# Two-layer masked graph attention with residual layer norm over 64 graphs

A Trainium2 kernel in raw Bass, and a series of changes to it. Each change is traced through the code, then its result is given.

The 64 graphs form 16 groups of four, and two groups form a pair; a unit `k = 4 * pair + u` is one layer of one group, with `u` 0 and 1 for layer 0 and `u` 2 and 3 for layer 1. Every engine runs the same `step` sequence from `run`: a prologue, a peeled first pair, a `Fori` over pairs 1 to 6, a peeled last pair and two closing steps. The tensor engine does transposes and three-term hi/lo matmuls into eight PSUM banks; the scalar engine makes hi parts, exponentials and normalized rows; the vector engine makes lo parts, masked scores, statistics and the residual; GpSimd multiplies by adjacency, builds the masks and applies the last affine; the sync engine moves data. Buffers such as `x_in`, `adj_in`, `c_sb` and `hT_hi` are doubled by group parity. Ordering between engines comes from semaphores whose counts only grow; in `step` most waits are computed from `pair`, `u` and `k`.

## The reference

~~~python
import numpy as np
import jax
import jax.numpy as jnp
def _softmax(x, axis=-1):
    return jax.nn.softmax(x, axis=axis)
def _gelu(x):
    return jax.nn.gelu(x, approximate=True)
def _silu(x):
    return jax.nn.silu(x)
def _sigmoid(x):
    return jax.nn.sigmoid(x)
def _layernorm(x, axis=-1, eps=1e-05):
    m = jnp.mean(x, axis=axis, keepdims=True)
    v = jnp.var(x, axis=axis, keepdims=True)
    return (x - m) / jnp.sqrt(v + eps)
def _scatter_add(tgt, idx, src, axis=0):
    return tgt.at[idx].add(src)
def _segment_sum(src, seg, n):
    return jax.ops.segment_sum(src, seg, n)
kernel_name = 'mk_adj_resnorm_d1_adj_r2_bd391c'
def setup_inputs(seed: int=0):
    np.random.seed(seed)
    _w = jnp.asarray
    def _rec_inputs():
        import jax
        import jax.numpy as jnp
        _gk = jax.random.key(seed)
        x = -0.0004039 + 1 * jax.random.normal(jax.random.fold_in(_gk, 1), (64, 128, 384), jnp.float32)
        _w = (1.0 + jnp.arange(128, dtype=jnp.float32)) ** (-0.5)
        _w = _w / _w.mean()
        _pij = jnp.clip(0.125 * _w[:, None] * _w[None, :], 0.0, 1.0)
        _a = jax.random.uniform(jax.random.fold_in(_gk, 2), (64, 128, 128)) < _pij
        _af = _a.astype(jnp.float32)
        adj = _af
        return (x, adj)
    x, adj = _rec_inputs()
    def _L0_gnn_setup():
        import jax, jax.numpy as jnp
        import numpy as np
        B, S, H, L = (32, 256, 384, 2)
        def _layer_norm(z, a, b, eps=0.001):
            mu = jnp.mean(z, axis=-1, keepdims=True)
            sigma = jnp.std(z, axis=-1, keepdims=True, ddof=1)
            return (z - mu) / (sigma + eps) * a + b
        key = jax.random.key(seed)
        ks = jax.random.split(key, 6)
        hidden_state = jax.random.normal(ks[0], (B, S, H), dtype=jnp.float32)
        adjacency_matrix = (jax.random.uniform(ks[1], (B, S, S)) < 0.2).astype(jnp.float32)
        W_left = 0.05 * jax.random.normal(ks[2], (L, H, H), dtype=jnp.float32)
        W_right = 0.05 * jax.random.normal(ks[3], (L, H, H), dtype=jnp.float32)
        W_lin = 0.05 * jax.random.normal(ks[4], (L, H, H), dtype=jnp.float32)
        b_lin = jnp.zeros((L, H), dtype=jnp.float32)
        ln_a = jnp.ones((L, H), dtype=jnp.float32)
        ln_b = jnp.zeros((L, H), dtype=jnp.float32)
        return {'hidden_state': hidden_state, 'adjacency_matrix': adjacency_matrix, 'W_left': W_left, 'W_right': W_right, 'W_lin': W_lin, 'b_lin': b_lin, 'ln_a': ln_a, 'ln_b': ln_b}
    _L0_gnn_all = _L0_gnn_setup()
    _L0_gnn_in = {k: v for k, v in _L0_gnn_all.items() if k in ('W_left', 'W_right', 'W_lin', 'b_lin', 'ln_a', 'ln_b')}
    del _L0_gnn_all
    return {'x': x, 'adj': adj, 'L0_gnn_W_left': _L0_gnn_in['W_left'], 'L0_gnn_W_right': _L0_gnn_in['W_right'], 'L0_gnn_W_lin': _L0_gnn_in['W_lin'], 'L0_gnn_b_lin': _L0_gnn_in['b_lin'], 'L0_gnn_ln_a': _L0_gnn_in['ln_a'], 'L0_gnn_ln_b': _L0_gnn_in['ln_b']}
def reference(x, adj, L0_gnn_W_left, L0_gnn_W_right, L0_gnn_W_lin, L0_gnn_b_lin, L0_gnn_ln_a, L0_gnn_ln_b):
    import jax
    import jax.numpy as jnp
    def _L0_gnn_ref(hidden_state, adjacency_matrix, W_left, W_right, W_lin, b_lin, ln_a, ln_b):
        import jax, jax.numpy as jnp
        import numpy as np
        B, S, H, L = (32, 256, 384, 2)
        def _layer_norm(z, a, b, eps=0.001):
            mu = jnp.mean(z, axis=-1, keepdims=True)
            sigma = jnp.std(z, axis=-1, keepdims=True, ddof=1)
            return (z - mu) / (sigma + eps) * a + b
        temper = float(np.sqrt(H))
        adj = adjacency_matrix
        adj_tri = jnp.triu(adj, k=1)
        diag_mask = jnp.triu(adj, k=0) - adj_tri
        h = hidden_state
        for l in range(L):
            m_left = jnp.einsum('bsh,oh->bso', h, W_left[l])
            m_right = jnp.einsum('bsh,oh->bso', h, W_right[l])
            u_left = jnp.einsum('bih,bjh->bij', h, m_left) / temper
            u_right = jnp.einsum('bih,bjh->bij', h, m_right) / temper
            u = u_left * adj_tri + u_left * diag_mask + u_right * jnp.swapaxes(adj_tri, 1, 2)
            delta_exp_u = jnp.exp(u) * adj
            attention = delta_exp_u / (jnp.sum(delta_exp_u, axis=2, keepdims=True) + 1e-10)
            h_lin = jnp.einsum('bsh,oh->bso', h, W_lin[l]) + b_lin[l]
            ctx = jnp.matmul(attention, h_lin)
            h = jax.nn.relu(_layer_norm(ctx, ln_a[l], ln_b[l]))
        return h
    x = _layernorm(x + _L0_gnn_ref(x, adj, L0_gnn_W_left, L0_gnn_W_right, L0_gnn_W_lin, L0_gnn_b_lin, L0_gnn_ln_a, L0_gnn_ln_b), axis=-1)
    return x
_drawn_inputs = setup_inputs
def setup_inputs(seed=0):
    import zlib
    import numpy as np
    out = dict(_drawn_inputs(seed))
    spreads = {'L0_gnn_b_lin': (0.0, 0.1), 'L0_gnn_ln_a': (1.0, 0.2), 'L0_gnn_ln_b': (0.0, 0.1)}
    factors = {}
    for name, (base, spread) in spreads.items():
        noise = np.random.default_rng([zlib.crc32(name.encode()), seed]).standard_normal(out[name].shape)
        drawn = base * np.exp(spread * noise) if base else spread * noise
        out[name] = jnp.asarray(drawn.astype(out[name].dtype))
    for name, factor in factors.items():
        out[name] = (out[name] * factor).astype(out[name].dtype)
    return out
~~~

## The kernel

This version passes the check below.

~~~python
from contextlib import ExitStack
from math import sqrt
import concourse.bass as bass
from concourse import mybir
ALU = mybir.AluOpType
ACT = mybir.ActivationFunctionType
F32 = mybir.dt.float32
F32R = mybir.dt.float32r
P = 128
def gnn_resnorm_kernel(nc, x, adj, w_left, w_right, w_lin, b_lin, ln_a, ln_b, out):
    B, S, H = x.shape
    L = w_left.shape[0]
    G = 4
    KC = H // P
    NO = 2 * KC
    PAIRS = B // G // 2
    HV = H + 2
    assert S == P and L == 2 and B % (2 * G) == 0
    SCALE = 1.0 / sqrt(H)
    BESSEL = sqrt(H / (H - 1))
    x_g = x.rearrange("(g q) s h -> g s q h", q=G)
    adj_g = adj.rearrange("(g q) s t -> g s q t", q=G)
    out_g = out.rearrange("(g q) s h -> g s q h", q=G)
    with ExitStack() as ctx:
        def sb(name, shape, dt=F32):
            return ctx.enter_context(nc.sbuf_tensor(name, shape, dt))
        def sem(name):
            return ctx.enter_context(nc.semaphore(name))
        w_hi = [[sb(f"w{d}{l}_hi", [P, KC, H], F32R) for d in "LR"] for l in range(L)]
        w_lo = [[sb(f"w{d}{l}_lo", [P, KC, H], F32R) for d in "LR"] for l in range(L)]
        wlin_hi = [sb(f"wlinT{l}_hi", [P, KC, H], F32R) for l in range(L)]
        wlin_lo = [sb(f"wlinT{l}_lo", [P, KC, H], F32R) for l in range(L)]
        hT_hi = [sb(f"hT_hi{i}", [P, KC, G, P], F32R) for i in range(2)]
        hT_lo = [sb(f"hT_lo{i}", [P, KC, G, P], F32R) for i in range(2)]
        n_hi = sb("n_hi", [P, KC, G, 2, P], F32R)
        n_lo = sb("n_lo", [P, KC, G, 2, P], F32R)
        v_hi = [sb(f"v_hi{i}", [P, G, HV], F32R) for i in range(2)]
        v_lo = [sb(f"v_lo{i}", [P, G, HV], F32R) for i in range(2)]
        e_hi = sb("e_hi", [P, G, P], F32R)
        e_lo = sb("e_lo", [P, G, P], F32R)
        um = sb("um", [P, 2, 2, 2, P])
        ex = sb("ex", [P, 2, 2, P])
        vb = sb("vb", [P, 2, H])
        h_full = sb("h_full", [P, 2, G * P])
        adjT = [sb(f"adjT{s}", [P, G, P]) for s in range(2)]
        mask = [sb(f"mask{s}", [P, G, 2, P]) for s in range(2)]
        adj_in = [sb(f"adj_in{s}", [P, G, P]) for s in range(2)]
        x_in = [sb(f"x_in{s}", [P, G, H]) for s in range(2)]
        x_res = sb("x_res", [P, G, H])
        c_sb = [sb(f"c_sb{i}", [P, G, HV]) for i in range(2)]
        y_out = sb("y_out", [P, G, H])
        b_bc = sb("b_bc", [P, L, H])
        a1_bc = sb("a1_bc", [P, H])
        b1_bc = sb("b1_bc", [P, H])
        a0_col = sb("a0_col", [P, KC])
        b0_col = sb("b0_col", [P, KC])
        ident = sb("ident", [P, P])
        side_of = sb("side_of", [P, 2, P])
        half = sb("half", [P, G])
        mhalf = sb("mhalf", [P, G])
        bn = sb("bn", [P, G, 6])
        mv = sb("mv", [P, G, 2])
        std = sb("std", [P, G])
        den = sb("den", [P, G])
        den2 = sb("den2", [P, G])
        gain = sb("gain", [P, G])
        shift = sb("shift", [P, G])
        fbn = sb("fbn", [P, G, 6])
        fmv = sb("fmv", [P, G, 2])
        fvar = sb("fvar", [P, G])
        rstd = sb("rstd", [P, G])
        def bank(name):
            return ctx.enter_context(nc.psum_tensor(name, [P, 512], F32))
        ps_v = [bank(f"ps_v{i}") for i in range(2)]
        ps_n = [bank(f"ps_n{i}") for i in range(2)]
        ps_u = [bank(f"ps_u{i}") for i in range(2)]
        ps_c = bank("ps_c")
        ps_t = bank("ps_t")
        d_x = [sem(f"d_x{s}") for s in range(2)]
        d_adj = [sem(f"d_adj{s}") for s in range(2)]
        d_xres = sem("d_xres")
        d_out = sem("d_out")
        d_w = [sem(f"d_w{i}") for i in range(3 * L)]
        d_small = sem("d_small")
        ident0 = sem("ident0")
        ident_ready = sem("ident_ready")
        dve_const = sem("dve_const")
        tri_ready = sem("tri_ready")
        pe_w = sem("pe_w")
        act_whi = sem("act_whi")
        dve_wlo = sem("dve_wlo")
        pe_t = sem("pe_t")
        pe_at = sem("pe_at")
        pe_v = sem("pe_v")
        pe_n = sem("pe_n")
        pe_u = sem("pe_u")
        pe_c = sem("pe_c")
        act_h = sem("act_h")
        act_thi = sem("act_thi")
        act_at = sem("act_at")
        act_vhi = sem("act_vhi")
        act_nhi = sem("act_nhi")
        act_exp = sem("act_exp")
        act_ehi = sem("act_ehi")
        act_c = sem("act_c")
        act_norm = sem("act_norm")
        dve_tlo = sem("dve_tlo")
        dve_vb = sem("dve_vb")
        dve_nlo = sem("dve_nlo")
        dve_um = sem("dve_um")
        dve_us = sem("dve_us")
        dve_bn = sem("dve_bn")
        dve_mv = sem("dve_mv")
        dve_den = sem("dve_den")
        dve_den2 = sem("dve_den2")
        dve_gain = sem("dve_gain")
        dve_shift = sem("dve_shift")
        dve_y = sem("dve_y")
        dve_fbn = sem("dve_fbn")
        dve_fmv = sem("dve_fmv")
        dve_fvar = sem("dve_fvar")
        dve_out = sem("dve_out")
        pool_vlo = sem("pool_vlo")
        pool_e = sem("pool_e")
        pool_elo = sem("pool_elo")
        pool_std = sem("pool_std")
        pool_rstd = sem("pool_rstd")
        pool_za = sem("pool_za")
        pool_z = sem("pool_z")
        pool_mask = sem("pool_mask")
        def need(eng, s, n):
            if not isinstance(n, int) or n > 0:
                eng.wait_ge(s, n)
        def run(eng, step):
            step(-1, 3, False, True, False, False)
            for u in range(4):
                step(0, u, True, True, u > 0, False)
            with eng.Fori(1, PAIRS - 1) as pair:
                for u in range(4):
                    step(pair, u, True, True, True, u < 2)
            for u in range(4):
                step(PAIRS - 1, u, True, u < 3, True, u < 2)
            step(PAIRS, 0, False, False, True, True)
            step(PAIRS, 1, False, False, False, True)
        block = ctx.enter_context(nc.Block())
        @block.sync
        def _(sp):
            w_src = [w_lin[0], w_left[0], w_right[0], w_lin[1], w_left[1], w_right[1]]
            stage = [c_sb[0][:, 0:3, 0:H], c_sb[1][:, 0:3, 0:H], y_out[:, 0:3, :], x_res[:, 0:3, :],
                     c_sb[1][:, 0:3, 0:H], y_out[:, 0:3, :]]
            def load_w(i):
                sp.dma_start(stage[i], w_src[i].rearrange("(c p) h -> p c h", p=P)).then_inc(d_w[i], 16)
            sp.dma_start(x_in[0][:, :, :], x_g[0]).then_inc(d_x[0], 16)
            load_w(0)
            load_w(1)
            load_w(2)
            sp.dma_start(adj_in[0][:, :, :], adj_g[0]).then_inc(d_adj[0], 16)
            sp.dma_start(b_bc[:, :, :], b_lin.rearrange("(o l) h -> o l h", o=1).to_broadcast([P, L, H]))\
                .then_inc(d_small, 16)
            with nc.allow_non_contiguous_dma(reason="384 words, once"):
                sp.dma_start(a0_col[:, :], ln_a[0].rearrange("(c p) -> p c", p=P)).then_inc(d_small, 16)
                sp.dma_start(b0_col[:, :], ln_b[0].rearrange("(c p) -> p c", p=P)).then_inc(d_small, 16)
            sp.dma_start(a1_bc[:, :], ln_a[1:2].to_broadcast([P, H])).then_inc(d_small, 16)
            sp.dma_start(b1_bc[:, :], ln_b[1:2].to_broadcast([P, H])).then_inc(d_small, 16)
            sp.dma_start(x_in[1][:, :, :], x_g[1]).then_inc(d_x[1], 16)
            sp.dma_start(adj_in[1][:, :, :], adj_g[1]).then_inc(d_adj[1], 16)
            load_w(3)
            sp.wait_ge(dve_wlo, 4)
            load_w(4)
            sp.wait_ge(dve_wlo, 5)
            load_w(5)
            def step(pair, u, this, after, before, before2):
                slot = u % 2
                if this and after and u == 0:
                    need(sp, pe_t, 3 * (4 * pair + 1))
                    sp.dma_start(x_in[0][:, :, :], x_g[2 * pair + 2]).then_inc(d_x[0], 16)
                    need(sp, pool_mask, 2 * (2 * pair + 1))
                    sp.dma_start(adj_in[0][:, :, :], adj_g[2 * pair + 2]).then_inc(d_adj[0], 16)
                pair_at = pair if isinstance(pair, int) else sp.snap(2 * pair)
                if before2:
                    need(sp, dve_y, 4 * (2 * (pair - 1) + slot + 1))
                if before2 and u == 0:
                    sp.dma_start(x_res[:, :, :], x_g[2 * pair - 1]).then_inc(d_xres, 16)
                if this and u == 1:
                    if isinstance(pair, int) and pair == 0:
                        sp.wait_ge(dve_wlo, 9)
                    sp.dma_start(x_res[:, :, :], x_g[2 * pair if isinstance(pair, int) else pair_at])\
                        .then_inc(d_xres, 16)
                if this and after and u == 0 or this and after and u == 1:
                    if u == 1:
                        need(sp, pe_t, 3 * (4 * pair + 2))
                        sp.dma_start(x_in[1][:, :, :], x_g[2 * pair + 3]).then_inc(d_x[1], 16)
                        need(sp, pool_mask, 2 * (2 * pair + 2))
                        sp.dma_start(adj_in[1][:, :, :], adj_g[2 * pair + 3]).then_inc(d_adj[1], 16)
                if before2:
                    need(sp, dve_out, 4 * (2 * (pair - 1) + slot + 1))
                    sp.dma_start(out_g[2 * (pair - 1) + slot], y_out[:, :, :]).then_inc(d_out, 16)
            def last_pair(pair, u, this, after, before, before2):
                if isinstance(pair, int) and pair == PAIRS - 1:
                    if u == 0:
                        step(pair, 0, False, False, before, before2)
                    elif u == 1:
                        sp.wait_ge(dve_y, 4 * (2 * (pair - 1) + 2))
                        sp.dma_start(x_res[:, :, :], x_g[2 * pair]).then_inc(d_xres, 16)
                        sp.wait_ge(dve_out, 4 * (2 * (pair - 1) + 2))
                        sp.dma_start(out_g[2 * (pair - 1) + 1], y_out[:, :, :]).then_inc(d_out, 16)
                else:
                    step(pair, u, this, after, before, before2)
            run(sp, last_pair)
            sp.wait_ge(d_out, 16 * 2 * PAIRS)
        @block.tensor
        def _(pe):
            def product3(dst, parts, first, last):
                s_hi, s_lo, m_hi, m_lo = parts
                nc.tensor.matmul(dst, s_hi, m_hi, start=first, stop=False)
                nc.tensor.matmul(dst, s_hi, m_lo, start=False, stop=False)
                return nc.tensor.matmul(dst, s_lo, m_hi, start=False, stop=last)
            def wlin_transposes(l, stage):
                pe.wait_ge(d_w[3 * l], 16)
                for c in range(KC):
                    if l > 0 or c > 0:
                        pe.wait_ge(dve_wlo, 5 * l + c)
                    for o in range(KC):
                        last = nc.tensor.transpose(ps_c[:, o * P:(o + 1) * P],
                                                   stage[:, o, c * P:(c + 1) * P], ident[:, :])
                    last.then_inc(pe_w, 1)
            def step(pair, u, this, after, before, before2):
                k = 4 * pair + u
                layer, hb = u // 2, u % 2
                pb = (u + 1) % 2
                first_unit = isinstance(pair, int) and k == 0
                def values(q):
                    if q == 0:
                        need(pe, dve_tlo, 3 * (k + 1))
                    need(pe, dve_vb, 4 * k + q - 1)
                    for c in range(KC):
                        last = product3(ps_v[q % 2][:, 0:H],
                                        (hT_hi[hb][:, c, q, :], hT_lo[hb][:, c, q, :],
                                         wlin_hi[layer][:, c, :], wlin_lo[layer][:, c, :]),
                                        c == 0, c == KC - 1)
                    last.then_inc(pe_v, 1)
                def projection(o):
                    ch, side = divmod(o, 2)
                    need(pe, dve_nlo, 6 * k + o - 1)
                    for c in range(KC):
                        last = product3(ps_n[o % 2][:, :],
                                        (w_hi[layer][side][:, c, ch * P:(ch + 1) * P],
                                         w_lo[layer][side][:, c, ch * P:(ch + 1) * P],
                                         hT_hi[hb][:, c, :, :], hT_lo[hb][:, c, :, :]),
                                        c == 0, c == KC - 1)
                    last.then_inc(pe_n, 1)
                def scores(q):
                    if q == 0:
                        need(pe, dve_nlo, 6 * (k + 1))
                    if q % 2 == 0:
                        need(pe, dve_um, 2 * (k - 1) + q // 2 + 1)
                    for c in range(KC):
                        last = product3(ps_u[q // 2][:, (q % 2) * 256:(q % 2) * 256 + 256],
                                        (hT_hi[hb][:, c, q, :], hT_lo[hb][:, c, q, :],
                                         n_hi[:, c, q, :, :], n_lo[:, c, q, :, :]),
                                        c == 0, c == KC - 1)
                    if q % 2:
                        last.then_inc(pe_u, 1)
                def context(q):
                    need(pe, pool_elo, 2 * (k - 1) + q // 2 + 1)
                    need(pe, pool_vlo, 4 * (k - 1) + q + 1)
                    need(pe, act_vhi, 4 * (k - 1) + q + 1)
                    need(pe, act_c, 4 * (k - 1) + q)
                    product3(ps_c[:, 0:HV], (e_hi[:, q, :], e_lo[:, q, :], v_hi[pb][:, q, :],
                                             v_lo[pb][:, q, :]), True, True).then_inc(pe_c, 1)
                def transposes(c):
                    if u in (0, 3):
                        tp = pair + (u == 3)
                        src = x_in[pb]
                        if c == 0:
                            need(pe, d_x[pb], 16 * (tp + 1))
                    else:
                        src = c_sb[pb]
                        if c == 0:
                            need(pe, act_norm, 4 * k)
                    if c:
                        if u in (0, 3):
                            need(pe, dve_tlo, 3 * (k + 1) + c)
                        else:
                            need(pe, act_h, 3 * (2 * pair + u - 1) + c)
                    elif u == 0:
                        need(pe, act_at, 2 * pair + 1)
                    elif u == 1:
                        need(pe, act_at, 2 * pair + 2)
                    elif u == 2:
                        need(pe, act_h, 3 * (2 * pair + 1))
                    else:
                        need(pe, act_h, 3 * (2 * pair + 2))
                    for q in range(G):
                        last = nc.tensor.transpose(ps_t[:, q * P:(q + 1) * P],
                                                   src[:, q, c * P:(c + 1) * P], ident[:, :])
                    last.then_inc(pe_t, 1)
                def adj_transposes():
                    if u in (0, 3):
                        tp = pair + (u == 3)
                        need(pe, d_adj[pb], 16 * (tp + 1))
                        need(pe, dve_tlo, 3 * (k + 2))
                        for q in range(G):
                            last = nc.tensor.transpose(ps_t[:, q * P:(q + 1) * P],
                                                       adj_in[pb][:, q, :], ident[:, :])
                        last.then_inc(pe_at, 1)
                if first_unit:
                    pe.wait_ge(dve_wlo, 5)
                if this:
                    values(0)
                    values(1)
                    values(2)
                if before:
                    context(0)
                if this:
                    values(3)
                if before:
                    context(1)
                if this:
                    projection(0)
                if before:
                    context(2)
                if this:
                    projection(1)
                if before:
                    context(3)
                if this:
                    for o in range(2, NO):
                        projection(o)
                if first_unit:
                    wlin_transposes(1, x_res)
                for q in range(G):
                    if after and q < KC:
                        transposes(q)
                    if after and q == KC:
                        adj_transposes()
                    if this:
                        scores(q)
            pe.wait_ge(ident_ready, 1)
            wlin_transposes(0, c_sb[0])
            run(pe, step)
        @block.scalar
        def _(act):
            def split_hi(piece_out, piece_in):
                nc.scalar.activation(piece_out, piece_in, ACT.Copy).then_inc(act_whi, 1)
            def wlin_hi_parts(l):
                for c in range(KC):
                    act.wait_ge(pe_w, KC * l + c + 1)
                    split_hi(wlin_hi[l][:, c, :], ps_c[:, 0:H])
            def w_hi_parts(l, stage):
                for side in range(2):
                    act.wait_ge(d_w[3 * l + 1 + side], 16)
                    split_hi(w_hi[l][side][:, :, :], stage[side])
            def step(pair, u, this, after, before, before2):
                k = 4 * pair + u
                hb, pb = u % 2, (u + 1) % 2
                first_unit = isinstance(pair, int) and k == 0
                def exponent(p):
                    need(act, dve_us, 2 * (k - 1) + p + 1)
                    nc.scalar.activation(ex[:, p], ex[:, p], ACT.Exp, scale=SCALE).then_inc(act_exp, 1)
                def e_high(p):
                    need(act, pool_e, 2 * (k - 1) + p + 1)
                    need(act, pe_c, 4 * (k - 2) + 2 * p + 2)
                    nc.scalar.activation(e_hi[:, 2 * p:2 * p + 2, :], ex[:, p], ACT.Copy)\
                        .then_inc(act_ehi, 1)
                def v_high(q):
                    need(act, dve_vb, 4 * k + q + 1)
                    need(act, pe_c, 4 * (k - 2) + q + 1)
                    nc.scalar.activation(v_hi[hb][:, q, 0:H], vb[:, q % 2, :], ACT.Copy)\
                        .then_inc(act_vhi, 1)
                def c_copy(q):
                    need(act, pe_c, 4 * (k - 1) + q + 1)
                    if u in (0, 3):
                        pass
                    nc.scalar.activation(c_sb[pb][:, q, :], ps_c[:, 0:HV], ACT.Copy).then_inc(act_c, 1)
                def n_high(o):
                    ch, side = divmod(o, 2)
                    need(act, pe_n, 6 * k + o + 1)
                    need(act, pe_u, 2 * k)
                    nc.scalar.activation(n_hi[:, ch, :, side, :],
                                         ps_n[o % 2][:, :].rearrange("p (q i) -> p q i", q=G),
                                         ACT.Copy).then_inc(act_nhi, 1)
                def normalize(q):
                    if q == 0:
                        need(act, dve_shift, k)
                    nc.scalar.activation(c_sb[pb][:, q, 0:H], c_sb[pb][:, q, 0:H], ACT.Identity,
                                         bias=shift[:, q:q + 1], scale=gain[:, q:q + 1])\
                        .then_inc(act_norm, 1)
                def h_high(c):
                    need(act, pe_t, 3 * (k + 1) + c + 1)
                    hi = hT_hi[pb][:, c, :, :]
                    if u in (0, 3):
                        nc.scalar.activation(hi, ps_t[:, :].rearrange("p (q i) -> p q i", q=G), ACT.Copy)\
                            .then_inc(act_thi, 1)
                        return
                    n = 3 * (2 * pair + u - 1) + c + 1
                    need(act, dve_tlo, 3 * (k + 1) + c - 1)
                    nc.scalar.activation(h_full[:, c % 2, :], ps_t[:, :], ACT.Relu,
                                         bias=b0_col[:, c:c + 1], scale=a0_col[:, c:c + 1])\
                        .then_inc(act_h, 1)
                    need(act, act_h, n)
                    nc.scalar.activation(hi, h_full[:, c % 2, :].rearrange("p (q i) -> p q i", q=G),
                                         ACT.Copy).then_inc(act_thi, 1)
                def adj_copy():
                    if u in (0, 3):
                        tp = pair + (u == 3)
                        need(act, pe_at, 2 * tp + pb + 1)
                        need(act, pool_e, 2 * k)
                        nc.scalar.activation(adjT[pb][:, :, :],
                                             ps_t[:, :].rearrange("p (q i) -> p q i", q=G), ACT.Copy)\
                            .then_inc(act_at, 1)
                if before:
                    exponent(0)
                if this:
                    v_high(0)
                if before:
                    e_high(0)
                    exponent(1)
                if this:
                    v_high(1)
                if before:
                    e_high(1)
                if this:
                    v_high(2)
                if before:
                    c_copy(0)
                if this:
                    v_high(3)
                if before:
                    c_copy(1)
                if this:
                    n_high(0)
                if before:
                    c_copy(2)
                if this:
                    n_high(1)
                if before:
                    c_copy(3)
                if this:
                    n_high(2)
                    n_high(3)
                if before:
                    for q in range(G):
                        normalize(q)
                if this:
                    n_high(4)
                    n_high(5)
                if first_unit:
                    wlin_hi_parts(1)
                    w_hi_parts(1, [c_sb[1][:, 0:KC, 0:H], y_out[:, 0:KC, :]])
                if after:
                    for c in range(KC):
                        h_high(c)
                    adj_copy()
            act.wait_ge(d_small, 16 * 5)
            wlin_hi_parts(0)
            w_hi_parts(0, [c_sb[1][:, 0:KC, 0:H], y_out[:, 0:KC, :]])
            run(act, step)
        @block.vector
        def _(dve):
            def split_lo(n, piece_out, whole, piece_hi):
                dve.wait_ge(act_whi, n)
                nc.vector.tensor_tensor(piece_out, whole, piece_hi.bitcast(F32), ALU.subtract)\
                    .then_inc(dve_wlo, 1)
            def weight_lo_parts(l, stage):
                for c in range(KC):
                    split_lo(5 * l + c + 1, wlin_lo[l][:, c, :], ps_c[:, 0:H], wlin_hi[l][:, c, :])
                for side in range(2):
                    split_lo(5 * l + 4 + side, w_lo[l][side][:, :, :], stage[side],
                             w_hi[l][side][:, :, :])
            def step(pair, u, this, after, before, before2):
                k = 4 * pair + u
                layer, hb = u // 2, u % 2
                pb = (u + 1) % 2
                first_unit = isinstance(pair, int) and k == 0
                j = 2 * (pair - 1) + u % 2
                def masked(p):
                    need(dve, pe_u, 2 * (k - 1) + p + 1)
                    if p == 0 and u in (1, 2):
                        need(dve, pool_mask, 2 * (2 * pair + u))
                    nc.vector.tensor_tensor(um[:, p].rearrange("p q s i -> p (q s i)"), ps_u[p][:, :],
                                            mask[pb][:, 2 * p:2 * p + 2].rearrange("p q s i -> p (q s i)"),
                                            ALU.mult).then_inc(dve_um, 1)
                    need(dve, dve_um, 2 * (k - 1) + p + 1)
                    need(dve, pool_elo, 2 * (k - 2) + p + 1)
                    nc.vector.tensor_tensor(ex[:, p], um[:, p, :, 0, :], um[:, p, :, 1, :],
                                            ALU.add).then_inc(dve_us, 1)
                def v_bias(q):
                    need(dve, pe_v, 4 * k + q + 1)
                    need(dve, pool_vlo, 4 * k + q - 1)
                    need(dve, act_vhi, 4 * k + q - 1)
                    nc.vector.tensor_tensor(vb[:, q % 2, :], ps_v[q % 2][:, 0:H], b_bc[:, layer, :],
                                            ALU.add).then_inc(dve_vb, 1)
                def n_low(o):
                    ch, side = divmod(o, 2)
                    need(dve, act_nhi, 6 * k + o + 1)
                    nc.vector.tensor_tensor(n_lo[:, ch, :, side, :],
                                            ps_n[o % 2][:, :].rearrange("p (q i) -> p q i", q=G),
                                            n_hi[:, ch, :, side, :].bitcast(F32),
                                            ALU.subtract).then_inc(dve_nlo, 1)
                def stats(q):
                    need(dve, act_c, 4 * (k - 1) + q + 1)
                    nc.vector.bn_stats(bn[:, q, :], c_sb[pb][:, q, 0:H]).then_inc(dve_bn, 1)
                def aggregate():
                    need(dve, dve_bn, 4 * k)
                    need(dve, dve_den2, k - 1)
                    nc.vector.tensor_scalar(den[:, :], c_sb[pb][:, :, H], 1e-10, 1e-3, ALU.add, ALU.mult)\
                        .then_inc(dve_den, 1)
                    for q in range(G):
                        nc.vector.bn_aggr(mv[:, q, :], bn[:, q, :]).then_inc(dve_mv, 1)
                def layernorm_scalars():
                    need(dve, pool_std, k)
                    need(dve, dve_den, k)
                    nc.vector.scalar_tensor_tensor(den2[:, :], std[:, :], BESSEL, den[:, :],
                                                   ALU.mult, ALU.add).then_inc(dve_den2, 1)
                    need(dve, dve_den2, k)
                    need(dve, act_norm, 4 * (k - 1))
                    nc.vector.reciprocal(gain[:, :], den2[:, :]).then_inc(dve_gain, 1)
                    need(dve, dve_gain, k)
                    nc.vector.scalar_tensor_tensor(shift[:, :], mv[:, :, 0], -1.0, gain[:, :],
                                                   ALU.mult, ALU.mult).then_inc(dve_shift, 1)
                def residual(q):
                    if q == 0:
                        need(dve, d_xres, 16 * (j + 1))
                    need(dve, pool_z, 4 * j + q + 1)
                    nc.vector.scalar_tensor_tensor(c_sb[hb][:, q, 0:H], c_sb[hb][:, q, 0:H], 0.0,
                                                   x_res[:, q, :], ALU.max, ALU.add).then_inc(dve_y, 1)
                    need(dve, dve_y, 4 * j + q + 1)
                    nc.vector.bn_stats(fbn[:, q, :], c_sb[hb][:, q, 0:H]).then_inc(dve_fbn, 1)
                def final_scalars():
                    for q in range(G):
                        nc.vector.bn_aggr(fmv[:, q, :], fbn[:, q, :]).then_inc(dve_fmv, 1)
                    need(dve, dve_fmv, 4 * (j + 1))
                    nc.vector.tensor_scalar(fvar[:, :], fmv[:, :, 1], 1e-5, None, ALU.add)\
                        .then_inc(dve_fvar, 1)
                def final_apply(q):
                    if q == 0:
                        need(dve, pool_rstd, j + 1)
                        need(dve, d_out, 16 * j)
                    nc.vector.tensor_scalar(y_out[:, q, :], c_sb[hb][:, q, 0:H], fmv[:, q, 0:1],
                                            rstd[:, q:q + 1], ALU.subtract, ALU.mult)\
                        .then_inc(dve_out, 1)
                def h_low(c):
                    need(dve, act_thi, 3 * (k + 1) + c + 1)
                    src = ps_t[:, :] if u in (0, 3) else h_full[:, c % 2, :]
                    nc.vector.tensor_tensor(hT_lo[pb][:, c, :, :], src.rearrange("p (q i) -> p q i", q=G),
                                            hT_hi[pb][:, c, :, :].bitcast(F32),
                                            ALU.subtract).then_inc(dve_tlo, 1)
                if before:
                    masked(0)
                if this:
                    v_bias(0)
                if before:
                    masked(1)
                if this:
                    for q in range(1, G):
                        v_bias(q)
                if before:
                    stats(0)
                if this:
                    n_low(0)
                if before:
                    stats(1)
                    stats(2)
                if this:
                    n_low(1)
                if before:
                    stats(3)
                    aggregate()
                if this:
                    n_low(2)
                if before:
                    layernorm_scalars()
                if before2:
                    residual(0)
                if this:
                    n_low(3)
                if before2:
                    residual(1)
                    residual(2)
                if this:
                    n_low(4)
                if before2:
                    residual(3)
                    need(dve, dve_fbn, 4 * (j + 1))
                if this:
                    n_low(5)
                if before2:
                    final_scalars()
                    final_apply(0)
                    final_apply(1)
                if first_unit:
                    weight_lo_parts(1, [c_sb[1][:, 0:KC, 0:H], y_out[:, 0:KC, :]])
                for c in range(KC):
                    if after:
                        h_low(c)
                if before2:
                    final_apply(2)
                    final_apply(3)
            nc.vector.memset(half[:, :], 0.5)
            nc.vector.memset(mhalf[:, :], -0.5)
            for i in range(2):
                nc.vector.memset(v_hi[i][:, :, H:HV].bitcast(F32), 1.0)
                last = nc.vector.memset(v_lo[i][:, :, H:HV].bitcast(F32), 0.0)
            last.then_inc(dve_const, 1)
            dve.wait_ge(d_small, 16 * 5)
            weight_lo_parts(0, [c_sb[1][:, 0:KC, 0:H], y_out[:, 0:KC, :]])
            run(dve, step)
        @block.gpsimd
        def _(pool):
            def step(pair, u, this, after, before, before2):
                k = 4 * pair + u
                hb, pb = u % 2, (u + 1) % 2
                j = 2 * (pair - 1) + u % 2
                i = 2 * pair + (u - 3) if u == 3 else 2 * pair - 1
                def times_adj(p):
                    need(pool, act_exp, 2 * (k - 1) + p + 1)
                    nc.gpsimd.tensor_tensor(ex[:, p], ex[:, p], adjT[pb][:, 2 * p:2 * p + 2, :], ALU.mult)\
                        .then_inc(pool_e, 1)
                def e_low(p):
                    need(pool, act_ehi, 2 * (k - 1) + p + 1)
                    need(pool, pe_c, 4 * (k - 2) + 2 * p + 2)
                    nc.gpsimd.tensor_tensor(e_lo[:, 2 * p:2 * p + 2, :], ex[:, p],
                                            e_hi[:, 2 * p:2 * p + 2, :].bitcast(F32), ALU.subtract)\
                        .then_inc(pool_elo, 1)
                def v_low(q):
                    need(pool, act_vhi, 4 * k + q + 1)
                    nc.gpsimd.tensor_tensor(v_lo[hb][:, q, 0:H], vb[:, q % 2, :],
                                            v_hi[hb][:, q, 0:H].bitcast(F32), ALU.subtract)\
                        .then_inc(pool_vlo, 1)
                if before:
                    times_adj(0)
                if this:
                    v_low(0)
                if before:
                    e_low(0)
                    times_adj(1)
                if this:
                    v_low(1)
                if before:
                    e_low(1)
                if this:
                    v_low(2)
                    v_low(3)
                if before:
                    need(pool, dve_mv, 4 * k)
                    nc.gpsimd.tensor_tensor(std[:, :], mv[:, :, 1], half[:, :], ALU.pow)\
                        .then_inc(pool_std, 1)
                if before and u in (0, 3):
                    for q in range(G):
                        need(pool, act_norm, 4 * (k - 1) + q + 1)
                        z = c_sb[pb][:, q, 0:H]
                        nc.gpsimd.tensor_tensor(z, z, a1_bc[:, :], ALU.mult).then_inc(pool_za, 1)
                        need(pool, pool_za, 4 * i + q + 1)
                        nc.gpsimd.tensor_tensor(z, z, b1_bc[:, :], ALU.add).then_inc(pool_z, 1)
                        if q == 0 and before2:
                            rstd_of(j)
                elif before2:
                    rstd_of(j)
                if after and u in (0, 3):
                    tp = pair + (u == 3)
                    need(pool, act_at, 2 * tp + pb + 1)
                    need(pool, dve_um, 2 * k)
                    for side, a in enumerate((adjT[pb], adj_in[pb])):
                        tri = side_of[:, side:side + 1, :].to_broadcast([P, G, P])
                        nc.gpsimd.tensor_tensor(mask[pb][:, :, side, :], a[:, :, :], tri, ALU.mult)\
                            .then_inc(pool_mask, 1)
            def rstd_of(j):
                need(pool, dve_fvar, j + 1)
                nc.gpsimd.tensor_tensor(rstd[:, :], fvar[:, :], mhalf[:, :], ALU.pow).then_inc(pool_rstd, 1)
            nc.gpsimd.memset(ident[:, :], 0.0).then_inc(ident0, 1)
            pool.wait_ge(ident0, 1)
            nc.gpsimd.affine_select(out=ident[:, :], in_=ident[:, :], compare_op=ALU.not_equal, fill=1.0,
                                    base=0, pattern=[[-1, P]], channel_multiplier=1).then_inc(ident_ready, 1)
            nc.gpsimd.memset(side_of[:, :, :], 1.0).then_inc(ident0, 1)
            pool.wait_ge(ident0, 2)
            nc.gpsimd.affine_select(out=side_of[:, 0, :], in_=side_of[:, 0, :], pattern=[[-1, P]],
                                    compare_op=ALU.is_ge, fill=0.0, base=0, channel_multiplier=1)\
                .then_inc(tri_ready, 1)
            nc.gpsimd.affine_select(out=side_of[:, 1, :], in_=side_of[:, 1, :], pattern=[[1, P]],
                                    compare_op=ALU.is_gt, fill=0.0, base=0, channel_multiplier=-1)\
                .then_inc(tri_ready, 1)
            pool.wait_ge(tri_ready, 2)
            pool.wait_ge(dve_const, 1)
            pool.wait_ge(d_small, 16 * 5)
            run(pool, step)
_INS = ["x", "adj", "L0_gnn_W_left", "L0_gnn_W_right", "L0_gnn_W_lin", "L0_gnn_b_lin", "L0_gnn_ln_a",
        "L0_gnn_ln_b"]
def kernel(**inputs):
    import numpy as _np
    import concourse.bacc as _bacc
    from concourse import mybir as _mybir
    from concourse.bass_utils import run_bass_kernel_spmd as _run
    nc = _bacc.Bacc("TRN2", target_bir_lowering=False, num_devices=1)
    arrays, args = {}, []
    for name in _INS:
        a = _np.ascontiguousarray(inputs[name])
        arrays[f"in_{name}_dram"] = a
        args.append(nc.dram_tensor(f"in_{name}_dram", a.shape, _mybir.dt.from_np(a.dtype),
                                   kind="ExternalInput").ap())
    out_shape = tuple(inputs["x"].shape)
    args.append(nc.dram_tensor("out_0_dram", out_shape, _mybir.dt.float32, kind="ExternalOutput").ap())
    gnn_resnorm_kernel(nc, *args)
    r = _run(nc, [arrays], core_ids=[0])
    return r.results[0]["out_0_dram"]
~~~

## The check

Each version is built for the chip and then run in the instruction-level simulator with its race detector on. The run must end, and the outputs must be finite and agree with the reference within bounds. A version can fail by a data race (a PSUM bank conflict among them), a semaphore race, a deadlock, NaN or inf, wrong values, a read of memory that it has not written, or a refusal by the build. The simulator fills memory that was never written with NaN and refuses most reads of bytes that still belong to an earlier tile.

## Change 1, to the kernel above

~~~diff
--- before.py
+++ after.py
@@ -83,8 +83,7 @@
         d_w = [sem(f"d_w{i}") for i in range(3 * L)]
         d_small = sem("d_small")
         ident0 = sem("ident0")
-        ident_ready = sem("ident_ready")
-        dve_const = sem("dve_const")
+        const_ready = sem("const_ready")
         tri_ready = sem("tri_ready")
         pe_w = sem("pe_w")
         act_whi = sem("act_whi")
@@ -174,6 +173,7 @@
                 if this and after and u == 0:
                     need(sp, pe_t, 3 * (4 * pair + 1))
                     sp.dma_start(x_in[0][:, :, :], x_g[2 * pair + 2]).then_inc(d_x[0], 16)
+                    need(sp, pe_at, 2 * pair + 1)
                     need(sp, pool_mask, 2 * (2 * pair + 1))
                     sp.dma_start(adj_in[0][:, :, :], adj_g[2 * pair + 2]).then_inc(d_adj[0], 16)
                 pair_at = pair if isinstance(pair, int) else sp.snap(2 * pair)
@@ -190,6 +190,7 @@
                     if u == 1:
                         need(sp, pe_t, 3 * (4 * pair + 2))
                         sp.dma_start(x_in[1][:, :, :], x_g[2 * pair + 3]).then_inc(d_x[1], 16)
+                        need(sp, pe_at, 2 * pair + 2)
                         need(sp, pool_mask, 2 * (2 * pair + 2))
                         sp.dma_start(adj_in[1][:, :, :], adj_g[2 * pair + 3]).then_inc(d_adj[1], 16)
                 if before2:
@@ -336,7 +337,7 @@
                         adj_transposes()
                     if this:
                         scores(q)
-            pe.wait_ge(ident_ready, 1)
+            pe.wait_ge(const_ready, 1)
             wlin_transposes(0, c_sb[0])
             run(pe, step)
         @block.scalar
@@ -602,7 +603,7 @@
             for i in range(2):
                 nc.vector.memset(v_hi[i][:, :, H:HV].bitcast(F32), 1.0)
                 last = nc.vector.memset(v_lo[i][:, :, H:HV].bitcast(F32), 0.0)
-            last.then_inc(dve_const, 1)
+            last.then_inc(const_ready, 1)
             dve.wait_ge(d_small, 16 * 5)
             weight_lo_parts(0, [c_sb[1][:, 0:KC, 0:H], y_out[:, 0:KC, :]])
             run(dve, step)
@@ -671,7 +672,7 @@
             nc.gpsimd.memset(ident[:, :], 0.0).then_inc(ident0, 1)
             pool.wait_ge(ident0, 1)
             nc.gpsimd.affine_select(out=ident[:, :], in_=ident[:, :], compare_op=ALU.not_equal, fill=1.0,
-                                    base=0, pattern=[[-1, P]], channel_multiplier=1).then_inc(ident_ready, 1)
+                                    base=0, pattern=[[-1, P]], channel_multiplier=1).then_inc(const_ready, 1)
             nc.gpsimd.memset(side_of[:, :, :], 1.0).then_inc(ident0, 1)
             pool.wait_ge(ident0, 2)
             nc.gpsimd.affine_select(out=side_of[:, 0, :], in_=side_of[:, 0, :], pattern=[[-1, P]],
@@ -681,7 +682,7 @@
                                     compare_op=ALU.is_gt, fill=0.0, base=0, channel_multiplier=-1)\
                 .then_inc(tri_ready, 1)
             pool.wait_ge(tri_ready, 2)
-            pool.wait_ge(dve_const, 1)
+            pool.wait_ge(const_ready, 2)
             pool.wait_ge(d_small, 16 * 5)
             run(pool, step)
 _INS = ["x", "adj", "L0_gnn_W_left", "L0_gnn_W_right", "L0_gnn_W_lin", "L0_gnn_b_lin", "L0_gnn_ln_a",
~~~

The change replaces `ident_ready` and `dve_const` with one semaphore, `const_ready`, and adds `pe_at` waits before both `adj_in` reloads. Two things are to be checked: whether `const_ready` at 1 guarantees that the `affine_select` on `ident` has finished before `wlin_transposes` reads it, and whether `pe_at` at `2 * pair + 1` and `2 * pair + 2` marks the last transposes reading `adj_in[0]` and `adj_in[1]`.

`const_ready` has two producers. The vector engine increments it after its last memset of `v_lo`; GpSimd increments it after `affine_select` has put the ones into `ident`. Each adds one, so the total is 2. The tensor engine waits for 1 and then enters `wlin_transposes(0, c_sb[0])`, where the one wait ahead of the first transposes, `d_w[0]` at 16, concerns only the weight load. The Trainium skill's page "Trainium Architecture — The Big Picture" states that the engines run their own instruction streams in parallel and synchronize only through semaphores.

Nothing orders the two producers against each other. If the memset finishes first, the count is 1 while `ident` may be unwritten, all zeros or partly filled, and the first transposes can multiply by that. Either engine can satisfy the wait, so a chip is exposed too. GpSimd's own wait for 2 needs both increments and is unambiguous.

`pe_at` reaches `2 * pair + 1` in step (`pair - 1`, 3), which reads `adj_in[0]`, and `2 * pair + 2` in step (`pair`, 0), which reads `adj_in[1]`. Those waits name the right transposes; the shared semaphore remains ambiguous.

Verdict: it fails with a semaphore race.

Result: the version failed with a semaphore race.

~~~text
SemaphoreRace: PE (I-193) waits for semaphore $114 const_ready >= 1, which can be met by DVE (I-3669) (incremented it to 1) and also by Pool (I-4920) (incremented it to 2): on hardware the wait may pass after either.
~~~

## Change 2, to the kernel above

~~~diff
--- before.py
+++ after.py
@@ -587,13 +587,16 @@
                     n_low(5)
                 if before2:
                     final_scalars()
+                if first_unit:
+                    weight_lo_parts(1, [c_sb[1][:, 0:KC, 0:H], y_out[:, 0:KC, :]])
+                if after:
+                    h_low(0)
+                    h_low(1)
+                if before2:
                     final_apply(0)
                     final_apply(1)
-                if first_unit:
-                    weight_lo_parts(1, [c_sb[1][:, 0:KC, 0:H], y_out[:, 0:KC, :]])
-                for c in range(KC):
-                    if after:
-                        h_low(c)
+                if after:
+                    h_low(2)
                 if before2:
                     final_apply(2)
                     final_apply(3)
@@ -604,7 +607,6 @@
                 last = nc.vector.memset(v_lo[i][:, :, H:HV].bitcast(F32), 0.0)
             last.then_inc(dve_const, 1)
             dve.wait_ge(d_small, 16 * 5)
-            weight_lo_parts(0, [c_sb[1][:, 0:KC, 0:H], y_out[:, 0:KC, :]])
             run(dve, step)
         @block.gpsimd
         def _(pool):
@@ -642,32 +644,34 @@
                 if this:
                     v_low(2)
                     v_low(3)
+                if before2:
+                    affine(hb, j, k - 2, 2)
+                    affine(hb, j, k - 2, 3)
                 if before:
                     need(pool, dve_mv, 4 * k)
                     nc.gpsimd.tensor_tensor(std[:, :], mv[:, :, 1], half[:, :], ALU.pow)\
                         .then_inc(pool_std, 1)
+                if this and u < 2:
+                    need(pool, act_at, 2 * pair + u + 1)
+                    need(pool, dve_um, 2 * (k - 1))
+                    for side, a in enumerate((adjT[hb], adj_in[hb])):
+                        tri = side_of[:, side:side + 1, :].to_broadcast([P, G, P])
+                        nc.gpsimd.tensor_tensor(mask[hb][:, :, side, :], a[:, :, :], tri, ALU.mult)\
+                            .then_inc(pool_mask, 1)
                 if before and u in (0, 3):
-                    for q in range(G):
-                        need(pool, act_norm, 4 * (k - 1) + q + 1)
-                        z = c_sb[pb][:, q, 0:H]
-                        nc.gpsimd.tensor_tensor(z, z, a1_bc[:, :], ALU.mult).then_inc(pool_za, 1)
-                        need(pool, pool_za, 4 * i + q + 1)
-                        nc.gpsimd.tensor_tensor(z, z, b1_bc[:, :], ALU.add).then_inc(pool_z, 1)
-                        if q == 0 and before2:
-                            rstd_of(j)
-                elif before2:
-                    rstd_of(j)
-                if after and u in (0, 3):
-                    tp = pair + (u == 3)
-                    need(pool, act_at, 2 * tp + pb + 1)
-                    need(pool, dve_um, 2 * k)
-                    for side, a in enumerate((adjT[pb], adj_in[pb])):
-                        tri = side_of[:, side:side + 1, :].to_broadcast([P, G, P])
-                        nc.gpsimd.tensor_tensor(mask[pb][:, :, side, :], a[:, :, :], tri, ALU.mult)\
-                            .then_inc(pool_mask, 1)
-            def rstd_of(j):
-                need(pool, dve_fvar, j + 1)
-                nc.gpsimd.tensor_tensor(rstd[:, :], fvar[:, :], mhalf[:, :], ALU.pow).then_inc(pool_rstd, 1)
+                    affine(pb, i, k - 1, 0)
+                if before2:
+                    need(pool, dve_fvar, j + 1)
+                    nc.gpsimd.tensor_tensor(rstd[:, :], fvar[:, :], mhalf[:, :], ALU.pow)\
+                        .then_inc(pool_rstd, 1)
+                if before and u in (0, 3):
+                    affine(pb, i, k - 1, 1)
+            def affine(buf, group, unit, q):
+                need(pool, act_norm, 4 * unit + q + 1)
+                z = c_sb[buf][:, q, 0:H]
+                nc.gpsimd.tensor_tensor(z, z, a1_bc[:, :], ALU.mult).then_inc(pool_za, 1)
+                need(pool, pool_za, 4 * group + q + 1)
+                nc.gpsimd.tensor_tensor(z, z, b1_bc[:, :], ALU.add).then_inc(pool_z, 1)
             nc.gpsimd.memset(ident[:, :], 0.0).then_inc(ident0, 1)
             pool.wait_ge(ident0, 1)
             nc.gpsimd.affine_select(out=ident[:, :], in_=ident[:, :], compare_op=ALU.not_equal, fill=1.0,
~~~

The change reorders `h_low` and `final_apply`, removes the `weight_lo_parts(0, ...)` call, splits the GpSimd affine work across two units, and moves the mask products. Two things are to be checked: whether `wlin_lo[0]` and `w_lo[0]` are written and `dve_wlo` reaches every awaited count, and whether `pool_z` at `4 * j + q + 1` still means quarter `q` of `c_sb[hb]` is finished.

`weight_lo_parts(0, ...)` was the only writer of `wlin_lo[0]` and `w_lo[0]`, and its five `split_lo` calls gave `dve_wlo` the counts 1 to 5. The remaining source is `weight_lo_parts(1, ...)`, inside the vector step of the first unit. On the tensor engine, `wlin_transposes(0, c_sb[0])` finishes c = 0, raises `pe_w` to 1, and for c = 1 waits for `dve_wlo` at 1.

The scalar engine splits that one piece, then `wlin_hi_parts(0)` waits for `pe_w` at 2, so it never enters `run`. The vector engine does enter `run`, and in the prologue `h_low(0)` waits for `act_thi` at 1, which only the scalar engine's `run` supplies. Tensor waits for vector, vector for scalar, scalar for tensor. The unwritten lo parts are a second fault, but `values` and `projection`, which read them, stand behind this wait.

On GpSimd, quarters 0 and 1 of a group are issued in one step, and quarters 2 and 3 open the affine work of the next, before the following group's. `pool_z` at `4 * j + q + 1` keeps its meaning, but no engine gets that far.

Verdict: it deadlocks.

Result: the version deadlocked.

~~~text
DeadlockException: Deadlock detected!
simulate(): machine quiescent with 69 timeline(s) still parked — deadlock:
  core 0 I-194: parked on DeviceAcquire { device: Engine { engine: PE, component: WAIT_STAGE }, role: OTHER, parts: DeviceParts { mask: 65535, mode: 0 } }
  core 0 I-194: parked on SemWait { wait: SyncWait { sync_type: semaphore, id: 119, ant_name: Some("dve_wlo"), wait_mode: sem_ge_imm, wait_value: Some(1), wait_reg: None }, receive_overhead_ns: 29 }
  core 0 I-195: parked on DeviceAcquire { device: Engine { engine: PE, component: WAIT_STAGE }, role: OTHER, parts: DeviceParts { mask: 65535, mode: 0 } }
  core 0 I-196: parked on DeviceAcquire { device: Engine { engine: PE, component: WAIT_STAGE }, role: OTHER, parts: DeviceParts { mask: 65535, mode: 0 } }
[cut]
~~~

## Change 3, to the kernel above

~~~diff
--- before.py
+++ after.py
@@ -502,12 +502,12 @@
                     need(dve, act_c, 4 * (k - 1) + q + 1)
                     nc.vector.bn_stats(bn[:, q, :], c_sb[pb][:, q, 0:H]).then_inc(dve_bn, 1)
                 def aggregate():
-                    need(dve, dve_bn, 4 * k)
-                    need(dve, dve_den2, k - 1)
+                    for q in range(G):
+                        if q == 0:
+                            need(dve, dve_bn, 4 * k)
+                        nc.vector.bn_aggr(mv[:, q, :], bn[:, q, :]).then_inc(dve_mv, 1)
                     nc.vector.tensor_scalar(den[:, :], c_sb[pb][:, :, H], 1e-10, 1e-3, ALU.add, ALU.mult)\
                         .then_inc(dve_den, 1)
-                    for q in range(G):
-                        nc.vector.bn_aggr(mv[:, q, :], bn[:, q, :]).then_inc(dve_mv, 1)
                 def layernorm_scalars():
                     need(dve, pool_std, k)
                     need(dve, dve_den, k)
@@ -528,6 +528,7 @@
                     need(dve, dve_y, 4 * j + q + 1)
                     nc.vector.bn_stats(fbn[:, q, :], c_sb[hb][:, q, 0:H]).then_inc(dve_fbn, 1)
                 def final_scalars():
+                    need(dve, dve_fbn, 4 * (j + 1))
                     for q in range(G):
                         nc.vector.bn_aggr(fmv[:, q, :], fbn[:, q, :]).then_inc(dve_fmv, 1)
                     need(dve, dve_fmv, 4 * (j + 1))
~~~

The change moves the `den` computation after the `bn_aggr` calls in `aggregate`, removes its `dve_den2` wait, and adds a `dve_fbn` wait in `final_scalars`. Two things are to be checked: whether another wait orders the previous unit's read of `den` before `den` is overwritten, and whether `dve_fbn` reaches `4 * (j + 1)` from instructions issued ahead of the added wait.

`den` is written by `tensor_scalar` in `aggregate` and read once, by the `scalar_tensor_tensor` that writes `den2` and increments `dve_den2`. Every step with `before` adds one, so step k leaves the count at k. In `layernorm_scalars`, `need(dve, dve_den2, k)` stands in front of `reciprocal`. In step k - 1 that line waits for k - 1, the count the deleted wait asked for, and it is earlier on the same queue. The old read has finished before the new write. The input column `c_sb[pb][:, :, H]` is covered by `stats`, which waits for `act_c` up to `4 * k`; `bn_aggr` keeps `dve_bn` at `4 * k`; the reader of `den` keeps `dve_den` at k.

`residual(q)` issues one `bn_stats` on `fbn` per quarter, four per `j`, so `residual(3)` brings `dve_fbn` to `4 * (j + 1)`. All four calls precede `final_scalars` in the vector step, and the wait printed right after `residual(3)` already asks for the same number. The added wait depends only on increments ahead of it, so the engine cannot park on itself.

Verdict: it passes the check.

Result: the version passed the check.

## Change 4, to the kernel above

~~~diff
--- before.py
+++ after.py
@@ -190,6 +190,7 @@
                     if u == 1:
                         need(sp, pe_t, 3 * (4 * pair + 2))
                         sp.dma_start(x_in[1][:, :, :], x_g[2 * pair + 3]).then_inc(d_x[1], 16)
+                        need(sp, pe_at, 2 * pair + 2)
                         need(sp, pool_mask, 2 * (2 * pair + 2))
                         sp.dma_start(adj_in[1][:, :, :], adj_g[2 * pair + 3]).then_inc(d_adj[1], 16)
                 if before2:
~~~

The change adds a wait on `pe_at` at `2 * pair + 2` before the sync engine reloads `adj_in[1]`. Two things are to be checked: whether the tensor engine can reach that count without any DMA the sync engine issues after the wait, and whether that count belongs to the transposes that read group `2 * pair + 1` from `adj_in[1]`.

The transposes that raise `pe_at` to `2 * pair + 2` are issued in tensor step (`pair`, 0). They wait for `d_adj[1]` at `16 * (pair + 1)`, filled by the startup load for pair 0 and by sync step (`pair - 1`, 1) afterwards, and for `dve_tlo` at `3 * (k + 2)`. The vector step feeding that count needs `d_xres` at `16 * (2 * pair - 1)` and `d_out` at `16 * (2 * pair - 2)`, both issued in sync step (`pair - 1`, 1) or earlier. The next sync line waits for `pool_mask` at `2 * (2 * pair + 2)`. Those products wait for `act_at` at `2 * pair + 2`, and that copy waits for `pe_at` at `2 * pair + 2`. The new wait ends no later than its successor, and no DMA behind it is needed.

`adj_transposes` adds one at `u == 3` and one at `u == 0`: the prologue gives 1, step (0, 0) gives 2, step (0, 3) gives 3, step (1, 0) gives 4. At `u == 0`, `pb` is 1 and `tp` is `pair`, so the count `2 * pair + 2` marks the read of group `2 * pair + 1` from `adj_in[1]`.

Verdict: it passes the check.

Result: the version passed the check.
